# A change to a kernel

A Trainium2 kernel in raw Bass. Each change is traced through the code before it is run; then its result is given, and at the end why.

## The inputs

From the reference program:

~~~python
kernel_name = 'mk_adaln_d1_jaxref_r4_58890e'
_drawn_inputs = setup_inputs
def setup_inputs(seed: int=0):
    np.random.seed(seed)
    _w = jnp.asarray
    def _L0_attn_setup():
        import jax, jax.numpy as jnp
        import numpy as np
        B, T, EMB, HEADS = (4, 512, 256, 16)
        CHUNK = EMB // HEADS
        key = jax.random.key(seed)
        kx, kq, kk, kv, ku = jax.random.split(key, 5)
        s = CHUNK ** (-0.5)
        return {'x': jax.random.normal(kx, (B, T, EMB), jnp.float32), 'Wq': jax.random.normal(kq, (CHUNK, CHUNK), jnp.float32) * s, 'Wk': jax.random.normal(kk, (CHUNK, CHUNK), jnp.float32) * s, 'Wv': jax.random.normal(kv, (CHUNK, CHUNK), jnp.float32) * s, 'Wu': jax.random.normal(ku, (EMB, EMB), jnp.float32) * EMB ** (-0.5), 'bu': jnp.zeros((EMB,), jnp.float32)}
    _L0_attn_in = _L0_attn_setup()
    def _L0_ffn_setup():
        import jax, jax.numpy as jnp
        import numpy as np
        E = 16
        K = 4
        NG = 4
        TG = 2
        SCALE = 2.5
        NORM_TOPK = True
        H = 256
        I = 128
        SH_I = I * 2
        B, S = (2, 512)
        key = jax.random.key(seed)
        ks = jax.random.split(key, 9)
        def w(k, shape, fan_in):
            return jax.random.normal(k, shape, jnp.float32) * (1.0 / np.sqrt(fan_in))
        return {'hidden_states': jax.random.normal(ks[0], (B, S, H), jnp.float32), 'gate_w': w(ks[1], (E, H), H), 'gate_bias': jnp.zeros((E,), jnp.float32), 'Wg': w(ks[2], (E, I, H), H), 'Wu': w(ks[3], (E, I, H), H), 'Wd': w(ks[4], (E, H, I), I), 'Ws_g': w(ks[5], (SH_I, H), H), 'Ws_u': w(ks[6], (SH_I, H), H), 'Ws_d': w(ks[7], (H, SH_I), SH_I)}
    _L0_ffn_in = _L0_ffn_setup()
    _L0_c = _w((lambda *s: np.random.randn(*s).astype(np.float32) * 0.05)(1, 256))
    _L0_wmod = _w((lambda *s: np.random.randn(*s).astype(np.float32) * 0.05)(256, 6 * 256) * 256 ** (-0.5))
    _d = {'L0_attn_x': _L0_attn_in['x'], 'L0_attn_Wq': _L0_attn_in['Wq'], 'L0_attn_Wk': _L0_attn_in['Wk'], 'L0_attn_Wv': _L0_attn_in['Wv'], 'L0_attn_Wu': _L0_attn_in['Wu'], 'L0_attn_bu': _L0_attn_in['bu'], 'L0_ffn_gate_w': _L0_ffn_in['gate_w'], 'L0_ffn_gate_bias': _L0_ffn_in['gate_bias'], 'L0_ffn_Wg': _L0_ffn_in['Wg'], 'L0_ffn_Wu': _L0_ffn_in['Wu'], 'L0_ffn_Wd': _L0_ffn_in['Wd'], 'L0_ffn_Ws_g': _L0_ffn_in['Ws_g'], 'L0_ffn_Ws_u': _L0_ffn_in['Ws_u'], 'L0_ffn_Ws_d': _L0_ffn_in['Ws_d'], 'L0_c': _L0_c, 'L0_wmod': _L0_wmod}
    _x0 = _d['L0_attn_x']
    _d['L0_attn_x'] = jax.random.normal(jax.random.fold_in(jax.random.key(seed), 1), (1, 4096, 256), dtype=_x0.dtype)
    del _x0
    return _d
def setup_inputs(seed=0):
    import zlib
    import numpy as np
    out = dict(_drawn_inputs(seed))
    spreads = {'L0_attn_bu': (0.0, 0.1), 'L0_ffn_gate_bias': (0.0, 0.1)}
    factors = {}
    for name, (base, spread) in spreads.items():
        noise = np.random.default_rng([zlib.crc32(name.encode()), seed]).standard_normal(out[name].shape)
        drawn = base * np.exp(spread * noise) if base else spread * noise
        out[name] = jnp.asarray(drawn.astype(out[name].dtype))
    for name, factor in factors.items():
        out[name] = (out[name] * factor).astype(out[name].dtype)
    return out
~~~

## The kernel

This version passes the check below. Parts that the changes do not touch are left out, as marked.

~~~python
from contextlib import ExitStack
import concourse.bass as bass
from concourse import mybir
F32 = mybir.dt.float32
F32R = mybir.dt.float32r
BF16 = mybir.dt.bfloat16
I32 = mybir.dt.int32
ALU = mybir.AluOpType
ACT = mybir.ActivationFunctionType
AX_X = mybir.AxisListType.X
P = 128
T = 4096
# ... lines 13 to 17 left out
BW = 512
NB = T // BW
# ... lines 20 to 34 left out
I = 128
# ... lines 36 to 42 left out
def row_of_ones(eng, t, slot, g):
    row = RG * g + ROWS
    return eng.dma_start(t["K"][slot][row:row + 1, :, :].rearrange("a p (m n) -> a (p m) n", n=BW).bitcast(F32),
                         t["ones"][0:1, :].unsqueeze(1).broadcast_to([1, HG // 2 * NB, BW]))
def load_k(eng, t, d, G, c0, c1, which):
    for ab in range(2):
        for part in range(3):
            load_k_part(eng, t, d, G, ab, part, c0, c1, which)
def load_k_part(eng, t, d, G, ab, part, c0, c1, which):
    rows = d["ks"][part % 2, HG * C * G:HG * C * (G + 1), c0:c1]
    r0 = RG * ab + C * part
    eng.dma_start(t["K"][G % 2][r0:r0 + C, :, c0:c1].bitcast(F32),
                  rows.rearrange("(p g c) n -> g c p n", g=2, c=C)[ab]).then_inc(which, 16)
def load_q(eng, t, d, n):
    G, j = BLOCKS[n]
    for ab in range(2):
        for part in range(3):
            rows = d["qs"][part // 2, HG * C * G:HG * C * (G + 1), j * BW:(j + 1) * BW]
# ... lines 61 to 63 left out
def prepare(nc, t, d):
    with ExitStack() as ctx:
        def sb(name, shape, dt):
            return ctx.enter_context(nc.sbuf_tensor(name, shape, dt))
        def sem(name):
            return ctx.enter_context(nc.semaphore(name))
# ... lines 70 to 80 left out
        V = t["V"]
# ... lines 82 to 102 left out
        s_pool, s_const, s_dve = sem("pool_chain"), sem("constants"), sem("dve_chain")
# ... lines 104 to 111 left out
        with nc.Block() as block:
            @block.sync
            def _(sp):
# ... lines 115 to 153 left out
            def _(pool):
# ... lines 155 to 168 left out
                pool.memset(half[:, :], -0.5).then_inc(s_const, 1)
                pool.wait_ge(s_const, 1)
# ... lines 171 to 179 left out
                link(pool.memset(t["idh"][:, :, :], 0.0))
                select(t["idh"][:, 0, :], ALU.not_equal, 1.0, 0, [[-1, P]], 1)
                select(t["idh"][:, 1, :], ALU.not_equal, 1.0, RG, [[-1, P]], 1)
                select(t["idh"][:, 1, :], ALU.not_equal, 1.0, -RG, [[-1, P]], 1)
                power(2)
                link(pool.memset(t["maskh"][:, 0, :], 0.0))
                select(t["maskh"][:, 0, :], ALU.is_ge, MASKED, 0, [[-1, P]], 1)
# ... lines 187 to 190 left out
                link(pool.tensor_tensor(t["maskh"][:, 1, :], swap[:, 0, :], swap[:, 1, :], ALU.add))
                power(3)
            @block.vector
            def _(dve):
# ... lines 195 to 199 left out
                dve.wait_ge(s_const, 1)
# ... lines 201 to 273 left out
            def _(act):
# ... lines 275 to 286 left out
                    for i in range(2):
                        ins = act.activation(
                            V[:, :, 2 * e + i, :].rearrange("p g (a c) -> p g a c", c=VC)[:, :, :, 0:C],
                            vps[:, i * D:(i + 1) * D].rearrange("p (g a c) -> p g a c", g=NG4, c=C), ACT.Copy)
                    ins.then_inc(s_vc, 1)
                act.wait_ge(s_v1, 1)
                modulated(0)
                for c, (b, s, w) in enumerate(chunks):
                    if s == 0 and w == 0 and b + 1 < NB:
                        modulated(b + 1)
                    act.wait_ge(s_qk, c + 1)
                    if c >= PR:
                        act.wait_ge(s_store[c % PR], 16 * (c // PR))
                    act.activation(hl[:, c % PR, 0, :], qk[c % QKR][:, :], ACT.Copy).then_inc(s_hi, 1)
                    if s == 0:
                        values(c)
            @block.tensor
            def _(pe):
                def columns(j0, j1):
                    for j in range(j0, j1):
                        for s in range(NS):
                            ins = pe.matmul(modp[:, j:j + 1], wmod[:, s, j * P:(j + 1) * P], scol[:, s:s + 1],
                                            start=(s == 0), stop=(s == NS - 1))
                    return ins
                pe.wait_ge(s_silu, 1)
                pe.wait_ge(s_wm, 16)
                columns(0, 4).then_inc(s_modp, 1)
                pe.wait_ge(s_const, 1)
                pe.wait_ge(s_wbd, 1)
                def turn(b):
                    pe.wait_ge(s_xn, TPB * (b + 1))
                    for s in range(NS):
                        if b:
                            pe.wait_ge(s_hT, NS * (b - 1) + s + 1)
                        for i in range(TPB):
                            ins = pe.transpose(tp[s][:, i * P:(i + 1) * P],
                                               xn[:, b % 2, i, s * P:(s + 1) * P], t["identf"][:, :])
                        ins.then_inc(s_tp, 1)
                def values(e):
                    if e:
                        pe.wait_ge(s_vc, e)
                    for i in range(2):
                        n = 2 * e + i
                        for s in range(NS):
                            ins = pe.matmul(vps[:, i * D + s * P:i * D + (s + 1) * P],
                                            hT[:, n // TPB, s, n % TPB * P:(n % TPB + 1) * P],
                                            wbd[:, 2, :], start=True, stop=True)
                    ins.then_inc(s_vp, 1)
                def gate_columns():
                    pe.wait_ge(s_wm2, 16)
                    pe.wait_ge(s_mod, 1)
                    pe.wait_ge(s_wide, 1)
                    for s in range(NS):
                        pe.matmul(tp[1][:, :], scolb[:, s, :], wmod[:, s, 3 * D:5 * D], start=(s == 0),
                                  stop=(s == NS - 1))
                    for s in range(NS):
                        pe.matmul(tp[0][:, 0:D], scolb[:, s, :], wmod[:, s, 5 * D:6 * D], start=(s == 0),
                                  stop=(s == NS - 1))
                    for s in range(NS):
                        ins = pe.matmul(modp[0:1, 16:16 + D], scol[:, s:s + 1], wmod[:, s, 2 * D:3 * D],
                                        start=(s == 0), stop=(s == NS - 1))
                    ins.then_inc(s_modp, 1)
                turn(0)
                for c, (b, s, w) in enumerate(chunks):
                    if s == 0 and w == 0:
                        if b + 1 < NB:
                            turn(b + 1)
                        pe.wait_ge(s_hT, 2 * b + 2)
                    if s == 1 and b == 1 and w == 0:
                        gate_columns()
                    if c >= QKR:
                        pe.wait_ge(s_lo, c - QKR + 1)
                    pe.matmul(qk[c % QKR][:, :], wbd[:, w, :], hT[:, b, s, :],
                              start=True, stop=True).then_inc(s_qk, 1)
                    if s == 0:
                        values(c)
                pe.wait_ge(s_mod, 2)
                pe.matmul(modp[:, :], ones1[:, :], grow[:, :], start=True, stop=True).then_inc(s_bc, 1)
PAIRS = HG // 2
QR = 6
# ... lines 367 to 372 stand in the diff
        return wide + narrow
    return wide[:2] + [k for pair in zip(narrow, wide[2:]) for k in pair] + wide[2 + len(narrow):]
BLOCKS = [(G, j) for G in range(NG4) for j in (range(NB) if G % 2 == 0 else range(NB - 1, -1, -1))]
STEPS = [(G, j, k) for G, j in BLOCKS for k in key_order(j)]
FIRST = [i for i, step in enumerate(STEPS) if i == 0 or STEPS[i - 1][:2] != step[:2]]
LAST = [i - 1 for i in FIRST[1:]] + [len(STEPS) - 1]
NUMBER = {gj: n for n, gj in enumerate(BLOCKS)}
PIECES = ((0, BW), (BW, 4 * BW), (4 * BW, T))
def query_start(j, k):
    return max(0, k - TPB * j) * P
def halves(s):
    c0 = query_start(*STEPS[s][1:])
    return [(max(c0, h), h + BW // 2) for h in (0, BW // 2) if c0 < h + BW // 2]
PIECES_BEFORE = [sum(len(halves(i)) for i in range(s)) for s in range(len(STEPS) + 1)]
DIAGONALS_BEFORE = [sum(k >= TPB * j for G, j, k in STEPS[:s]) for s in range(len(STEPS) + 1)]
def attention_order():
    jobs = []
    for n, (G, j) in enumerate(BLOCKS):
        own = [(n, p, r, c, BW if c < j else (r + 1) * P) for r in range(TPB) for c in range(j + 1)
               for p in range(PAIRS)]
        jobs += [(x, i == 0, i == len(own) - 1) for i, x in enumerate(own)]
    upto = [sum(PAIRS * TPB * (j + 1) for G, j in BLOCKS[:n + 1]) for n in range(len(BLOCKS))]
    marks = [(FIRST[n] - 3.0, upto[n]) for n in range(len(BLOCKS)) if n <= NB or n >= 3 * NB]
    def target(now):
        for (s0, c0), (s1, c1) in zip(marks, marks[1:]):
            if now < s1:
                return c0 + (c1 - c0) * max(0.0, now - s0) / (s1 - s0)
        return marks[-1][1]
    pieces = [(s, h) for s in range(len(STEPS)) for h in range(len(halves(s)))]
    events, turned, closed = [], [], []
    ring, sent, asked, weighed = [0], [0], [0], [0]
    def ask(finished):
        while asked[0] < min(len(BLOCKS), finished + QR):
            events.append(("Q", asked[0]))
            asked[0] += 1
    def scores(now, most=len(jobs)):
        until = sent[0] + most
        while sent[0] < min(until, len(jobs)) and target(now) >= sent[0] + 1 - 1e-6:
            x, first, last = jobs[sent[0]]
            if x[0] >= asked[0]:
                return
            events.append(("S", (ring[0], x, first)))
            ring[0] += 1
            sent[0] += 1
            if last:
                events.append(("NM", x[0]))
                turned.append((now + 1.0, x[0]))
    def closing(now):
        before = len(events)
        while turned and turned[0][0] <= now:
            n = turned.pop(0)[1]
            events.extend([("MT", (ring[0], n)), ("M", n)])
            ring[0] += 1
        while closed and closed[0][0] <= now:
            events.append(("YO", (ring[0], closed.pop(0)[1])))
            ring[0] += 1
        return 1 if len(events) > before and now >= FIRST[NB] else len(jobs)
    def weigh(now, upto_piece):
        while weighed[0] < upto_piece:
            s, h = pieces[weighed[0]]
            events.append(("PV", (s, h)))
            weighed[0] += 1
            if s in LAST and h == len(halves(s)) - 1:
                events.append(("OD", LAST.index(s)))
                closed.append((now + 2.0, LAST.index(s)))
    cut_at = [s for n, (G, j) in enumerate(BLOCKS) for s in range(FIRST[n] + 9, FIRST[n] + TPB * (j + 1) - 2, 5)]
    cut_at = cut_at[:3 * U]
    assert len(cut_at) == 3 * U
    asked[0] = 3
    scores(0)
    closing(1.0)
    ask(0)
    for s, (G, j, k) in enumerate(STEPS):
        if 0 <= s - 16 < 6:
            events.append(("K", (1, s - 16, None)))
        for G2 in (2, 3):
            first = LAST[NUMBER[(G2 - 2, 7 if G2 == 2 else 0)]] + 4
            if 0 <= s - first < 6:
                events.append(("K", (G2, s - first, None)))
        if s % 4 == 1 and 0 <= s // 4 - 6 < FILLS:
# ... lines 453 to 474 left out
def attend(nc, t, d):
    with ExitStack() as ctx:
        def sb(name, shape, dt):
            return ctx.enter_context(nc.sbuf_tensor(name, shape, dt))
        def sem(name):
            return ctx.enter_context(nc.semaphore("at_" + name))
        t["K"].append(sb("K1", [P, PAIRS, T], F32R))
        K, Q = t["K"], t["Q"]
        V, idh, maskh = t["V"], t["idh"], t["maskh"]
# ... lines 484 to 492 left out
        S = [ctx.enter_context(nc.psum_tensor(f"S{i}", [P, 2, BW], F32)) for i in range(S_RING)]
# ... lines 494 to 496 left out
        s_k = [None] + [sem(f"k{G}_in") for G in range(1, NG4)]
        s_q = t["s_q"]
        s_m = [sem(f"m_in{i}") for i in range(2)]
        s_ones, s_zero = t["s_ones"], sem("o_zero")
        s_full, s_free, s_nm = sem("s_full"), sem("s_free"), sem("nm_full")
        s_st, s_exp, s_pv, s_od, s_y = sem("st_full"), sem("exp_done"), sem("pv_done"), sem("od_done"), sem("y_chain")
        s_tri = sem("triangle_cleared")
        s_pad, s_pads = sem("pad_made"), sem("pads_out")
        s_wl, s_wp, s_ws = sem("w_in"), sem("w_parts"), sem("w_out")
        events = attention_order()
        ring_of = {(kind, e[1]): e[0] for kind, e in events if kind in ("MT", "YO")}
        def needs(eng):
            reached = {}
            def need(name, which, value):
                if value > reached.get(name, 0):
                    reached[name] = value
                    eng.wait_ge(which, value)
            return need
        def units_before(n):
            return HG * (LAST[n] + 1)
        with nc.Block() as block:
            @block.sync
            def _(sp):
                need = needs(sp)
                for g in range(2):
                    row_of_ones(sp, t, 1, g).then_inc(s_ones[1], 16)
                for kind, e in events:
                    if kind == "K":
                        G, i, _ = e
                        if G > 1:
                            need("st", s_st, HG * (TPB * NB * (NB + 1) // 2) * (G - 1))
                        load_k_part(sp, t, d, G, i // 3, i % 3, 0, T, s_k[G])
                    elif kind == "Q":
                        if e >= QR:
                            need("st", s_st, units_before(e - QR))
                        load_q(sp, t, d, e)
                    elif kind == "M":
                        need("free", s_free, ring_of[("MT", e)] + 1)
                        for ab in range(2):
                            row = RG * ab + ROWS
                            sp.dma_start(
                                Q[row:row + 1, e % QR, :, :].rearrange("a p (r q) -> a (p r) q", q=P).bitcast(F32),
                                mrow[PAIRS * TPB * ab:PAIRS * TPB * (ab + 1), e % 2, :].bitcast(F32)
                            ).then_inc(s_m[e % 2], 16)
                    elif kind == "PF":
                        need("pad", s_pad, 2)
                        c0 = NG * (e % TPB)
                        sp.dma_start(d["lists"][e * P:(e + 1) * P, :], pad[:, c0:c0 + XW]).then_inc(s_pads, 16)
                    elif kind == "WL":
                        need("wp", s_wp, 3 * e)
                        sp.dma_start(wraw[:, :], d["wcat"][e // 3][:, e % 3 * D:e % 3 * D + D]).then_inc(s_wl, 16)
                    elif kind == "WS":
                        need("wp", s_wp, 3 * e + 3)
                        for i, name in enumerate(("whi", "wlo")):
                            sp.dma_start(d[name][e // 3][:, e % 3 * D:e % 3 * D + D], wcut[:, i, :].bitcast(F32)
                                         ).then_inc(s_ws, 16)
                need("ws", s_ws, 32 * 3 * U)
                need("pads", s_pads, 16 * FILLS)
            @block.gpsimd
            def _(pool):
                need = needs(pool)
                pool.memset(pad[:, 0:D + E], 0.0).then_inc(s_pad, 1)
                pool.iota(pad[:, D + E:D + E + TPB * NG], [[P, TPB], [0, NG]], base=2 * T, channel_multiplier=1,
                          allow_small_or_imprecise_dtypes=True).then_inc(s_pad, 1)
                for kind, e in events:
                    if kind == "WP":
                        need("wl", s_wl, 16 * (e + 1))
                        need("ws", s_ws, 32 * e)
                        if e % 3 == 2:
                            pool.tensor_tensor(wraw[:, :], wraw[:, :], t["gbB"][:, :], ALU.mult).then_inc(s_wp, 1)
                            need("wp", s_wp, 3 * e + 1)
                        pool.tensor_copy(wcut[:, 0, :], wraw[:, :]).then_inc(s_wp, 1 + (e % 3 < 2))
                        need("wp", s_wp, 3 * e + 2)
                        pool.tensor_tensor(wcut[:, 1, :], wraw[:, :], wcut[:, 0, :], ALU.subtract).then_inc(s_wp, 1)
                    elif kind == "ST" and e[1] == 1:
                        s = e[0]
                        G, j, k = STEPS[s]
                        if k >= TPB * j:
                            c0 = query_start(j, k)
                            need("exp", s_exp, HG * (s + 1))
                            tri = prob[:, s % NP, :, c0:c0 + P]
                            pool.affine_select(out=tri, in_=tri, compare_op=ALU.is_ge, fill=0.0, base=0,
                                               pattern=[[0, HG], [1, P]], channel_multiplier=-1).then_inc(s_tri, 1)
# ... lines 580 to 585 stand in the diff
                        G, j = BLOCKS[n]
                        if first:
                            need(f"q{n % QR}", s_q[n % QR], 16 * 6 * (n // QR + 1))
                            if G:
                                need(f"k{G}", s_k[G], 16 * 6)
                        if G == 0:
                            i = 0 if c == 0 else 1 if c < 4 else 2
                            need(f"piece{i}", s_piece[i], 16 * 6)
                        need("free", s_free, slot - S_RING + 1)
                        out = S[slot % S_RING]
                        diag = c == j
                        for ab in range(2):
                            g = slice(RG * ab, RG * ab + ROWS)
                            ins = pe.matmul(out[:, ab, 0:w], Q[g, n % QR, p, r * P:(r + 1) * P],
                                            K[G % 2][g, p, c * BW:c * BW + w], start=True, stop=not diag)
                        if diag:
                            for h in range(2):
                                for ab in range(2):
                                    g = slice(RG * ab, RG * (ab + 1))
                                    ins = pe.matmul(out[:, ab, r * P:(r + 1) * P], idh[g, h, :], maskh[g, h, :],
                                                    start=False, stop=h == 1)
                        ins.then_inc(s_full, 1)
                    elif kind == "ST":
                        s, p = e
                        G, j, k = STEPS[s]
                        n = NUMBER[(G, j)]
                        if s in FIRST and p == 0:
                            need(f"m{n % 2}", s_m[n % 2], 16 * 2 * (n // 2 + 1))
                            need(f"ones{G % 2}", s_ones[G % 2], 16 * 2)
                        u = HG * s + 2 * p
                        need("exp", s_exp, u - ST_BANKS + 2)
                        c0 = query_start(j, k)
                        for ab in range(2):
                            g = slice(RG * ab, RG * ab + SROWS)
                            pe.matmul(ST[(u + ab) % ST_BANKS][:, c0:BW], K[G % 2][g, p, k * P:(k + 1) * P],
                                      Q[g, n % QR, p, c0:BW], start=True, stop=True).then_inc(s_st, 1)
                    elif kind == "PV":
                        s, h = e
                        G, j, k = STEPS[s]
                        if s in FIRST:
                            need("zero", s_zero, 1)
                            need("od", s_od, NUMBER[(G, j)])
                        if k >= TPB * j:
                            need("tri", s_tri, DIAGONALS_BEFORE[s + 1])
                        else:
                            need("exp", s_exp, HG * (s + 1))
                        c0, c1 = halves(s)[h]
                        for a in range(HG):
                            ins = pe.matmul(O[32 * a:32 * a + VC, c0:c1], V[:, G, k, VC * a:VC * (a + 1)],
                                            prob[:, s % NP, a, c0:c1], start=s in FIRST and h == 0,
                                            stop=s in LAST, tile_position=(0, 32 * a),
                                            skip_group_check=True)
                        ins.then_inc(s_pv, 1)
                    elif kind == "MT":
                        slot, n = e
                        need("nm", s_nm, n + 1)
# ... lines 642 to 647 stand in the diff
                        need("free", s_free, slot - S_RING + 1)
                        for i in range(TPB):
                            ins = pe.transpose(S[slot % S_RING][:, 0, i * P:(i + 1) * P],
                                               od[:, n % 2, i * P:(i + 1) * P], t["identf"][:, :])
                        ins.then_inc(s_full, 1)
            @block.scalar
            def _(act):
                need = needs(act)
                for kind, e in events:
                    if kind == "ST":
                        s, p = e
                        G, j, k = STEPS[s]
                        c0 = query_start(j, k)
                        if s >= NP:
                            need("pv", s_pv, PIECES_BEFORE[s - NP + 1])
                        for ab in range(2):
                            u = HG * s + 2 * p + ab
                            need("st", s_st, u + 1)
                            act.activation(prob[:, s % NP, 2 * p + ab, c0:BW], ST[u % ST_BANKS][:, c0:BW],
                                           ACT.Exp).then_inc(s_exp, 1)
                    elif kind == "OD":
                        need("pv", s_pv, PIECES_BEFORE[LAST[e] + 1])
                        if e >= 2:
                            need("full", s_full, ring_of[("YO", e - 2)] + 1)
                        act.activation(od[:, e % 2, :], O[:, :], ACT.Copy).then_inc(s_od, 1)
            @block.vector
            def _(dve):
                need = needs(dve)
                dve.memset(O[:, :], 0.0).then_inc(s_zero, 1)
                for kind, e in events:
                    if kind == "S":
                        slot, (n, p, r, c, w), first = e
                        need("full", s_full, slot + 1)
                        if first and n >= 2:
                            need("nm", s_nm, n - 1)
                        a, step = TPB * p + r, PAIRS * TPB
                        dve.tensor_reduce(mx[:, n % 2, a:a + step + 1:step, c], S[slot % S_RING][:, :, 0:w],
                                          AX_X, ALU.max).then_inc(s_free, 1)
                    elif kind == "NM":
                        need("free", s_free, slot + 1)
                        if e >= 2:
                            need("full", s_full, ring_of[("MT", e - 2)] + 1)
                        dve.tensor_reduce(nm[:, e % 2, :], mx[:, e % 2, :, 0:BLOCKS[e][1] + 1], AX_X, ALU.max,
                                          negate=True).then_inc(s_nm, 1)
                    elif kind == "MT":
                        slot_m, n = e
                        need("full", s_full, slot_m + 1)
                        if n >= 2:
                            need(f"m{n % 2}", s_m[n % 2], 16 * 2 * (n // 2))
                        dve.tensor_copy(mrow[:, n % 2, :], S[slot_m % S_RING][0:HG * TPB, 0, 0:P]
                                        ).then_inc(s_free, 1)
                    elif kind == "YO":
                        slot_y, n = e
                        G, j = BLOCKS[n]
                        need("full", s_full, slot_y + 1)
                        m = S[slot_y % S_RING][:, 0, :].rearrange("p (i a c) -> p i a c", i=TPB, c=32)
                        dve.reciprocal(rl[:, n % 2, :, :], m[:, :, :, C]).then_inc(s_y, 1)
                        need("y", s_y, n + 1)
                        dve.tensor_tensor(
                            t["y"][:, TPB * j:TPB * j + TPB, HG * C * G:HG * C * (G + 1)].rearrange(
                                "p i (a c) -> p i a c", c=C), m[:, :, :, 0:C],
                            rl[:, n % 2, :, :].unsqueeze(3).broadcast_to([P, TPB, HG, C]),
                            ALU.mult).then_inc(s_free, 1)
def project(nc, t, d, whole):
    with ExitStack() as ctx:
        def sb(name, shape, dt):
            return ctx.enter_context(nc.sbuf_tensor(name, shape, dt))
        def sem(name):
            return whole.enter_context(nc.semaphore(name))
        wu = sb("wu", [P, NS, D], F32)
        gwT = sb("gwT", [P, NS, E], F32)
        yT = sb("yT", [P, NS, BW], F32)
        h2 = sb("h2", [P, 2, NS, BW], F32)
        stats = sb("stats2", [P, 2, TPB, 6], F32)
        mv = sb("mv2", [P, 2, TPB, 2], F32)
        ve = sb("ve2", [P, 2, TPB], F32)
        rstd = sb("rstd2", [P, 2, TPB], F32)
        down = sb("minus_mean", [P, 2, TPB], F32)
        half = sb("half2", [P, TPB], F32)
        r = t["routing"]
# ... lines 728 to 730 left out
        gl = [ctx.enter_context(nc.psum_tensor(f"gl{i}", [P, BW], F32)) for i in range(2)]
# ... lines 732 to 738 left out
        s_gl, s_sig, s_mask, s_place = sem("gl"), sem("sigmoid"), sem("chosen"), sem("place")
# ... lines 740 to 742 left out
        s_const, s_xm, s_mul = sem("route_constants"), sem("x_normed"), sem("x_scaled")
        xe = t["xe"]
        STEPS = NB + 4
# ... lines 746 to 761 left out
        def scalar(act):
# ... lines 763 to 771 left out
            def sigmoid(g):
                act.wait_ge(s_gl, g + 1)
                act.activation(r["scores"][g], gl[g][:, 0:QT * E].rearrange("p (a n) -> p a n", n=E),
# ... lines 775 to 799 left out
        def gpsimd(pool):
# ... lines 801 to 812 left out
            link(pool.memset(r["every"], 1.0))
            link(pool.tensor_copy(r["earlier"], r["every"]))
            link(pool.affine_select(out=r["earlier"], in_=r["earlier"], compare_op=ALU.is_gt, fill=0.0,
# ... lines 816 to 823 left out
            pool.memset(r["carry"][:, 0, :], 0.0).then_inc(s_const, 1)
# ... lines 825 to 842 left out
        def vector(dve):
# ... lines 844 to 852 left out
            def route(steps):
                for _ in range(steps if routing["left"] else 0):
# ... lines 855 to 867 left out
                    dve.tensor_tensor(x, x, pj[i][:, :].rearrange("p (a n) -> p a n", a=2),
                                      ALU.add).then_inc(s_x1r, 1)
                    route(3)
                dve.wait_ge(s_x1r, 2 * b + 2)
                for i in range(TPB):
                    dve.bn_stats(stats[:, b % 2, i, :], x_of(b)[:, i, :]).then_inc(s_dve, 1)
                    n[0] += 1
                    route(2)
                dve.wait_ge(s_dve, n[0])
                for i in range(TPB):
                    ins = dve.bn_aggr(mv[:, b % 2, i, :], stats[:, b % 2, i, :])
                link(ins)
                dve.tensor_scalar(ve[:, b % 2, :], mv[:, b % 2, :, 1], EPS, None, ALU.add).then_inc(s_ve, 1)
            def modulated(b):
                rows = xe[:, TPB * b:TPB * b + TPB, 0:D]
                if b == 0:
                    dve.wait_ge(s_const, 1)
                dve.wait_ge(s_xm, TPB * (b + 1))
                dve.tensor_tensor(rows, rows, t["modB"][:, 1, :].unsqueeze(1).broadcast_to([P, TPB, D]),
                                  ALU.mult).then_inc(s_mul, 1)
                route(5)
                dve.wait_ge(s_mul, b + 1)
                dve.tensor_tensor(rows, rows, t["modB"][:, 0, :].unsqueeze(1).broadcast_to([P, TPB, D]),
                                  ALU.add).then_inc(s_xn, 1)
                route(5)
            def routed():
                dve.wait_ge(s_sig, 1)
                dve.wait_ge(s_bias, 16)
                yield from choose(dve, t, 0, s_mask)
                dve.wait_ge(s_place, 1)
                yield from place_rows(dve, t, 0, gl[0][:, QT * E:QT * (E + 2 * NG)])
            for k in range(STEPS):
                if 0 <= k - 1 < NB:
                    residual(k - 1)
                if 0 <= k - 2 < NB:
                    modulated(k - 2)
                if k == 7:
                    routing["left"] = routed()
            route(6 * NT)
            dve.nop().then_inc(s_rows, 1)
        def tensor(pe):
            def turn(b):
                for s in range(NS):
                    if b >= 1:
                        pe.wait_ge(s_yT, NS * (b - 1) + s + 1)
                    for i in range(TPB):
                        ins = pe.transpose(tpy[s][:, i * P:(i + 1) * P],
                                           t["y"][:, TPB * b + i, s * P:(s + 1) * P], t["identf"][:, :])
                    ins.then_inc(s_tpy, 1)
            def proj(b):
                pe.wait_ge(s_yT, NS * (b + 1))
                for i in range(TPB):
                    if b >= 1 and i % 2 == 0:
                        pe.wait_ge(s_x1r, 2 * (b - 1) + i // 2 + 1)
                    for s in range(NS):
                        ins = pe.matmul(pj[i // 2][:, (i % 2) * D:(i % 2 + 1) * D],
                                        yT[:, s, i * P:(i + 1) * P], wu[:, s, :],
                                        start=(s == 0), stop=(s == NS - 1))
                    if i % 2:
                        ins.then_inc(s_pj, 1)
            def normed(b):
                pe.wait_ge(s_xn, b + 1)
                for s in range(NS):
                    if b >= 1:
                        pe.wait_ge(s_h2, NS * (b - 1) + s + 1)
                    for i in range(TPB):
                        ins = pe.transpose(tpx[s][:, i * P:(i + 1) * P],
                                           xe[:, TPB * b + i, s * P:(s + 1) * P], t["identf"][:, :])
                    ins.then_inc(s_tpx, 1)
            def logits(b):
                pe.wait_ge(s_h2, NS * (b + 1))
                for i in range(TPB):
                    m = b % 4 * TPB + i
                    for s in range(NS):
                        ins = pe.matmul(gl[b // 4][:, m * E:(m + 1) * E],
                                        h2[:, b % 2, s, i * P:(i + 1) * P], gwT[:, s, :],
                                        start=(s == 0), stop=(s == NS - 1))
                if b % 4 == 3:
                    ins.then_inc(s_gl, 1)
            for k in range(STEPS):
# ... lines 948 to 956 stand in the diff
                    normed(k - 3)
                if 0 <= k - 4 < NB:
                    logits(k - 4)
                if k == 8:
                    pe.wait_ge(s_mask, 1)
                    count_places(pe, t, 0, gl[0][:, QT * E:QT * (E + 2 * NG)]).then_inc(s_place, 1)
    return sync, scalar, gpsimd, vector, tensor
QT = 4 * TPB
def routing_space(buf):
    sizes = (("sc0", QT * E), ("sc1", QT * E), ("sfc", QT * E), ("left", QT * E), ("earlier", P), ("every", P),
             ("first_row", QT * NG), ("chosen0", QT * NG), ("chosen1", QT * NG), ("gs", QT * NG), ("grank", QT * NG),
             ("gtmp", QT * NG), ("place", QT * NG), ("top", QT * 8), ("wsum", QT), ("both", QT), ("later", QT),
             ("carry", 3 * NG), ("bias", E), ("steps8", NB), ("upto4", NG * NG), ("tile_no", NTILES),
             ("tile_16", NTILES), ("ntile", NG), ("cum", NG), ("skip", NTILES), ("row_f", NTILES))
    r, at = {}, 0
    for name, n in sizes:
        r[name] = buf[:, at:at + n]
        at += n
    assert at <= EPG * BW
    for name in ("sc0", "sc1", "sfc", "left"):
        r[name] = r[name].rearrange("p (t e) -> p t e", e=E)
    for name in ("first_row", "chosen0", "chosen1", "gs", "grank", "gtmp", "place", "upto4", "carry"):
        r[name] = r[name].rearrange("p (t e) -> p t e", e=NG)
    r["top"] = r["top"].rearrange("p (t k) -> p t k", k=8)
    r["scores"], r["chosen"] = [r["sc0"], r["sc1"]], [r["chosen0"], r["chosen1"]]
    flat = r["sfc"].rearrange("p t e -> p (t e)")
    r["past"] = flat[:, 0:NTILES * NG].rearrange("p (t e) -> p t e", e=NG)
    r["over"] = flat[:, NTILES * NG:NTILES * NG + NG * NB].rearrange("p (e n) -> p e n", n=NB)
    r["all_g"] = flat[:, NTILES * NG + NG * NB:NTILES * NG + NG * NB + NTILES]
    return r
def choose(dve, t, g, s_mask):
    r = t["routing"]
    score, mask, grank, gtmp, gs = r["scores"][g], r["chosen"][g], r["grank"], r["gtmp"], r["gs"]
    sfc, left, top, wsum = r["sfc"], r["left"], r["top"], r["wsum"]
    for i in range(NG):
        ins = dve.memset(grank[:, :, i:i + 1], float(NG - 1 - i))
    yield ins
    yield dve.tensor_tensor(sfc, score, r["bias"].unsqueeze(1).broadcast_to([P, QT, E]), ALU.add)
    g4 = sfc.rearrange("p t (g k) -> p t g k", k=E // NG)
    twos = sfc.rearrange("p t (m k) -> p t m k", k=2)
    big, small = left[:, :, 0:2 * NG], left[:, :, 2 * NG:4 * NG]
    dve.tensor_tensor(big, twos[:, :, :, 0], twos[:, :, :, 1], ALU.max)
    yield dve.tensor_tensor(small, twos[:, :, :, 0], twos[:, :, :, 1], ALU.min)
    big, small = (v.rearrange("p t (g k) -> p t g k", k=2) for v in (big, small))
    dve.tensor_tensor(gs, big[:, :, :, 0], big[:, :, :, 1], ALU.max)
    dve.tensor_tensor(gtmp, big[:, :, :, 0], big[:, :, :, 1], ALU.min)
    yield dve.tensor_tensor(top[:, :, 0:NG], small[:, :, :, 0], small[:, :, :, 1], ALU.max)
    yield dve.tensor_tensor(gtmp, gtmp, top[:, :, 0:NG], ALU.max)
    yield dve.tensor_tensor(gs, gs, gtmp, ALU.add)
    for k in range(1, NG):
        m = NG - k
        yield dve.tensor_tensor(gtmp[:, :, 0:m], gs[:, :, 0:m], gs[:, :, k:NG], ALU.is_ge)
        yield dve.tensor_tensor(grank[:, :, k:NG], grank[:, :, k:NG], gtmp[:, :, 0:m], ALU.add)
        yield dve.tensor_tensor(grank[:, :, 0:m], grank[:, :, 0:m], gtmp[:, :, 0:m], ALU.subtract)
    dve.tensor_scalar(mask, grank, float(TG) - 0.5, None, ALU.is_lt).then_inc(s_mask, 1)
    dve.wait_ge(s_mask, 1)
    yield dve.tensor_tensor(g4, g4, mask.unsqueeze(3).broadcast_to([P, QT, NG, E // NG]), ALU.mult)
    yield dve.tensor_scalar(gtmp, mask, -1.0, -MASKED, ALU.add, ALU.mult)
    yield dve.tensor_tensor(g4, g4, gtmp.unsqueeze(3).broadcast_to([P, QT, NG, E // NG]), ALU.add)
    for i in range(QT):
        ins = dve.max(top[:, i, :], sfc[:, i, :])
    yield ins
    yield dve.memset(top[:, :, TOPK:8], MASKED)
    for i in range(QT):
        ins = dve.match_replace(left[:, i, :], top[:, i, :], sfc[:, i, :], MASKED)
    yield ins
    yield dve.tensor_tensor(left, sfc, left, ALU.is_gt)
    yield dve.tensor_tensor(score, score, left, ALU.mult)
    yield dve.tensor_reduce(wsum, score, AX_X, ALU.add)
    yield dve.tensor_scalar(wsum, wsum, 1e-20, None, ALU.add)
    yield dve.reciprocal(wsum, wsum)
    yield dve.tensor_scalar(wsum, wsum, RSCALE, None, ALU.mult)
    xe = t["xe"][:, g * QT:(g + 1) * QT, :]
    dve.tensor_tensor(xe[:, :, D:D + E], score, wsum.unsqueeze(2).broadcast_to([P, QT, E]), ALU.mult)
    slots = xe[:, :, D + E:XW]
    yield dve.tensor_copy(slots[:, :, 0], t["token2"][:, g * QT:(g + 1) * QT])
    for k in range(1, NG):
        yield dve.tensor_tensor(slots[:, :, k], slots[:, :, k - 1], mask[:, :, k - 1], ALU.add)
def count_places(pe, t, g, out):
    r = t["routing"]
    mask = r["chosen"][g].rearrange("p t e -> p (t e)")
    pe.matmul(out[:, 0:QT * NG], r["earlier"], mask, start=True, stop=True)
    return pe.matmul(out[:, QT * NG:2 * QT * NG], r["every"], mask, start=False, stop=True, skip_group_check=True)
def place_rows(dve, t, g, counted):
    r = t["routing"]
    place, both, later = r["place"], r["both"], r["later"]
# ... lines 1043 to 1096 left out
def experts(nc, t, d, project_sync, project_scalar, project_gpsimd, project_vector, project_tensor):
    jobs = [("S", b) for b in range(FIRST_S)] + [("R", r) for r in range(NTILES)] \
        + [("S", b) for b in range(FIRST_S, NB)]
    job_of = {job: q for q, job in enumerate(jobs)}
    items, ends = [], []
    for q, (kind, x) in enumerate(jobs):
        n = 2 if kind == "S" else EPG
# ... lines 1104 to 1107 left out
    weighed_at = {("R", q + 1): 1 if jobs[q][0] == "S" else 2 for q in range(len(jobs) - 1) if jobs[q + 1][0] == "R"}
# ... lines 1109 to 1120 left out
    with ExitStack() as ctx:
        def sb(name, shape, dt):
            return ctx.enter_context(nc.sbuf_tensor(name, shape, dt))
        def sem(name):
            return ctx.enter_context(nc.semaphore("ex_" + name))
# ... lines 1126 to 1144 left out
        slot = sb("slot", [P, 2, TPB], F32)
# ... lines 1146 to 1169 left out
        with nc.Block() as block:
            @block.sync
            def _(sp):
# ... lines 1173 to 1232 left out
            def _(pool):
# ... lines 1234 to 1281 left out
            def _(pe):
                project_tensor(pe)
                need = needs(pe)
                def turn(q):
# ... lines 1286 to 1289 left out
                    for half in range(NS):
                        for i in range(TPB):
                            rows = xe[:, TPB * x + i, :] if kind == "S" else xs[:, i, :]
# ... lines 1293 to 1362 left out
            def _(act):
# ... lines 1364 to 1401 left out
            def _(dve):
# ... lines 1403 to 1412 left out
                def slots(r):
                    need("xs", s_xs, 16 * (r + 1))
                    need("slot", s_slot, r)
# ... lines 1416 to 1421 left out
                    dve.tensor_reduce(slot[:, r % 2, :], pick[:, :, :], AX_X, ALU.add).then_inc(s_slot, 1)
                    need("slot", s_slot, r + 1)
                    if r >= 4:
                        need("sc", s_sc, 16 * TPB * (r - 3))
                    dve.tensor_copy(idt[:, r % 4, :], slot[:, r % 2, :]).then_inc(s_idt, 1)
                def begin(b):
                    rows = xe[:, TPB * b:TPB * b + TPB, 0:D]
                    need("tp", s_tp, written[("T", job_of[("S", b)])])
# ... lines 1430 to 1435 left out
                def take(q):
                    kind, x = jobs[q]
                    need("tp", s_tp, written[("B", q)])
                    if kind == "S":
# ... lines 1440 to 1445 left out
                def combine(h):
                    rows = xe[:, 2 * h:2 * h + 2, 0:D]
                    need("tpf", s_tpf, use_of[("B", job_of[("S", h // 2)])] + 1)
# ... lines 1449 to 1470 left out
                for it, (q, k, last) in enumerate(items):
                    kind, x = jobs[q]
                    if kind == "S" and k == 0:
# ... lines 1474 to 1499 left out
def build(nc, d):
    with ExitStack() as ctx:
        def sb(c, name, shape, dt):
            return c.enter_context(nc.sbuf_tensor(name, shape, dt))
# ... lines 1504 to 1513 left out
        with ExitStack() as mid:
            t["gab"] = sb(mid, "gab", [P, 2 * D], F32)
            t["modB"] = sb(mid, "modB", [P, 2, D], F32)
            with ExitStack() as early:
                t["idh"] = sb(early, "idh", [P, 2, P], BF16)
                t["maskh"] = sb(early, "maskh", [P, 2, P], BF16)
# ... lines 1520 to 1532 left out
            for name, shape, dt in (("token2", [P, NT], F32), ("rows", [P, NT, TG], I32), ("group4", [P, NG], F32),
                                    ("tile_g", [P, NTILES], F32), ("tile_unit", [P, NTILES], I32),
                                    ("tile_row", [P, NTILES], I32), ("tile_cw", [P, NTILES], I32)):
                t[name] = ctx.enter_context(nc.sbuf_tensor(name, shape, dt, side="right"))
# ... lines 1537 to 1541 left out
def kernel(**inputs):
# ... lines 1543 to 1547 left out
        both = _np.concatenate([w, s.reshape(2, I, D)], axis=0)
# ... lines 1549 to 1559 left out
    d = {k[3:]: nc.dram_tensor(k, v.shape, mybir.dt.from_np(v.dtype), kind="ExternalInput").ap()
# ... lines 1561 to 1574 left out
~~~

## The check

Each version is built for the chip and then run in the instruction-level simulator with its race detector on. The run must end, and the outputs must be finite and agree with the reference within bounds. A version can fail by a data race, a semaphore race, a deadlock, NaN or inf, wrong values, a read of memory that it has not written, or a refusal by the build. The simulator fills memory that was never written with NaN and refuses most reads of bytes that still belong to an earlier tile.

## Change 1, to the kernel above

~~~diff
--- before.py
+++ after.py
@@ -367,6 +367,7 @@
 NP = 4
 ST_BANKS = 3
 S_RING = 2
+BUSY = 12
 def key_order(j):
     wide, narrow = list(range(TPB * j + 1)), list(range(TPB * j + 1, TPB * (j + 1)))
     if j == 0:
@@ -580,6 +581,10 @@
             @block.tensor
             def _(pe):
                 need = needs(pe)
+                spare = maskh[:, :, :].rearrange("p h n -> p (h n)")
+                def keep_busy(out, times):
+                    for _ in range(times):
+                        pe.matmul(out, idh[:, 0, :], spare[:, 0:out.shape[-1]], start=True, stop=True)
                 for kind, e in events:
                     if kind == "S":
                         slot, (n, p, r, c, w), first = e
@@ -642,6 +647,8 @@
                         need("free", s_free, slot - S_RING + 1)
                         pe.transpose(S[slot % S_RING][0:HG * TPB, 0, 0:P], nm[:, n % 2, :],
                                      t["identf"][:, :]).then_inc(s_full, 1)
+                        if n < NB:
+                            keep_busy(S[slot % S_RING][:, 1, 0:2 * P], BUSY)
                     elif kind == "YO":
                         slot, n = e
                         need("od", s_od, n + 1)
@@ -948,9 +955,11 @@
                 if k < NB:
                     turn(k)
                 if k == 1:
+                    pe.wait_ge(s_const, 1)
+                    for _ in range(BUSY):
+                        pe.matmul(gl[1][:, 0:P], r["every"], r["earlier"], start=True, stop=True)
                     pe.wait_ge(s_wus, NS)
                     pe.wait_ge(s_gw, 16)
-                    pe.wait_ge(s_const, 1)
                 if 0 <= k - 1 < NB:
                     proj(k - 1)
                 if 0 <= k - 3 < NB:
~~~

### Trace

1. The diff, hunk by hunk.
   - Hunk 1 adds the constant `BUSY = 12`.
   - Hunk 2, in `attend`'s PE block, adds `spare`, a `[P, 256]` view of `maskh` (BF16), and `keep_busy(out, times)`, which issues matmuls with stationary `idh[:, 0, :]` and moving `spare`.
   - Hunk 3, in event "MT", adds 12 matmuls into `S[slot % S_RING][:, 1, 0:2 * P]` when `n < NB` (8). They carry no semaphore.
   - Hunk 4, in `project`'s PE part at `k == 1`, moves `pe.wait_ge(s_const, 1)` ahead of the `s_wus` and `s_gw` waits. It adds 12 matmuls of `r["every"]` and `r["earlier"]` into `gl[1][:, 0:P]`.

2. Shapes of `keep_busy`. `idh` and `maskh` are both `[P, 2, P]` BF16. The out slice is `[128, 256]`, so `out.shape[-1]` = 256 and `spare[:, 0:256]` is the whole tile. K = 128, M = 128, N = 256, which is 1 KiB of fp32 per partition and inside one bank. Operands are in SBUF and the output is in PSUM, so TensorE may run it.

3. Are all read bytes written? `pool.memset(t["idh"][:, :, :], 0.0)` covers `idh`. `memset(t["maskh"][:, 0, :])` and the `tensor_tensor` into `t["maskh"][:, 1, :]` cover both halves of `maskh` on 128 partitions. These run in `prepare`'s own block. The unchanged diagonal matmuls in `attend` read the same tiles. Both tiles belong to `early`, in `mid`.

4. Which banks? `S` is `[P, 2, BW]` F32, 4 KiB, so index 0 and index 1 are two banks. `S` takes 4 banks, `ST` 3 and `O` 1, totalling 8. The MT transpose writes index 0 and the filler writes index 1.

5. Does the filler collide with a DVE read? The transpose increments `s_full` before the filler runs, so DVE may read at once. That read is `S[slot_m % S_RING][0:HG * TPB, 0, 0:P]`, index 0 only: a different bank. The preceding occupant of index 1 is slot-2, read by `tensor_reduce(... S[...][:, :, 0:w])`. For slot 10, the PE first does `need("free", s_free, 9)`, and nine increments mean slots 0 to 8 are consumed; slot 8 is that occupant. The wait precedes the transpose, and so the filler. Closed by the `need("free", ...)` line.

6. The next occupant, slot 12: its score matmuls write both banks from the same PE. They wait for `s_free` 11, which says MT's copy is done but nothing about the filler. The Trainium skill states that MATMULs start and complete in program order, so the filler lands first. DVE reads after `s_full` 13, set by slot 12's last matmul, hence after the filler too. If w is 128, the stale filler columns 128 to 255 lie outside `0:w`. If slot 12 is a "YO", its readers touch index 0 only.

7. Do different row tiles meet in index 1? The filler uses all 128 rows, so it shares the array with no concurrent row tile. The earlier ab = 1 tile was drained through slot 8's `s_free`; the later one follows a full-array matmul in order.

8. Written bits. The filler's `start=True` clears index 1's bank. Is a group open there? Each "S" event issues its whole group, diagonal parts included, before another event, and the filler sits in its own ring slot. `O`, whose group does stay open over steps, is another bank. The next score matmul has `start=True`, so no filler value is added.

9. Counts: `s_full` still gets one increment per slot, so DVE's `slot + 1` waits hold.

10. `project`, `k == 1`: are `every` and `earlier` ready? Pool runs `link(pool.memset(r["every"], 1.0))`, then the linked copy and `affine_select`, and later the `carry` memset with `then_inc(s_const, 1)`. `link`'s body is left out. The moved `wait_ge(s_const, 1)` stands before the fillers, and it is the same wait that `count_places` relied on for these operands. Each is `[P, 128]`, and N = 128 fits the bank.

11. Can the reordered waits lock? Before the change the PE met all three waits at this point with no increment in between, and it still signals nothing between them. Whatever `s_wus` needed from `turn(0)` and `turn(1)` has been issued already. No new cycle.

12. `gl[1]`: its next printed writer is `logits(4)` at k = 8, with `start=(s == 0)` on the same queue. That clears the bank's written bits and overwrites each group's 16 columns. The sigmoid waits `s_gl >= g + 1`, so 2 for g = 1, signalled after b = 7. At k = 1, `gl[0]` is untouched and `place_rows` uses `gl[0]` only. `attend`'s PSUM use ended with its block. Lines 728-730 are left out; the printed lines show no other user of `gl[1]` this early. Columns 0 to 127 are fully rewritten by m = 0 to 7.

13. Weighing: nothing fails in the printed lines. The riskiest new access is the unsignalled write to `S[...][:, 1, 0:256]`, closed ahead by `need("free", s_free, slot - S_RING + 1)` and behind by in-order PE completion before the next `s_full`. The forecast is that the version passes.

Verdict before the run: it passes the check (chance of passing: 93 in 100).

### Result

The version passed the check. It also gave the right result on a Trainium2 chip.

## Why change 1 passed

A near version failed with a data race:

~~~text
PsumBankConflict: PSUM bank conflict (core 0): DVE READ(S0) and the earlier PE WRITE(S0) both use PSUM bank 0, partitions 0-31, and nothing orders them: the earlier instruction is PE instruction #182 and engine DVE is only synchronized with PE instructions through #181.
Prior Instruction I-2187 :  PE Matmult out=[dt.float32@S0_set+128:[[1024, 128], [1, 256]]] in=[dt.bfloat16@maskh_set:[[256, 128], [1, 256]], dt.bfloat16@idh_set:[[256, 128], [1, 128]]] start_tensor_calc=True stop_tensor_calc=True tile_size=(128, 128) tile_position=(0, 0) 
[cut]
~~~

From that version to this one:

~~~diff
--- before.py
+++ after.py
@@ -611,6 +611,4 @@
                                                     start=False, stop=h == 1)
                         ins.then_inc(s_full, 1)
-                        if G == 0 and w < BW:
-                            keep_busy(out[:, 0, w:min(BW, w + 2 * P)], 1)
                     elif kind == "ST":
                         s, p = e
~~~

The easiest place to break is the filler after the MT transpose. It is issued after `then_inc(s_full, 1)`, so DVE may already be reading that slot. The destination saves it: `S[slot % S_RING][:, 1, 0:2 * P]` lies in the second 2 KiB bank, while DVE's copy reads `S[slot_m % S_RING][0:HG * TPB, 0, 0:P]`, the first. Earlier readers of the second bank are finished by `need("free", s_free, slot - S_RING + 1)`. Later readers wait for a later `s_full`, and the PSUM and TensorE pages say matmuls complete in program order, so the filler has landed by then.

The near version had the same helper after a score group's increment, aimed at `out[:, 0, w:min(BW, w + 2 * P)]`. The message shows PE #182 writing `S0_set+128` over 256 columns, which fits w = 128, while DVE is synchronized only through #181. DVE's read, likely the `tensor_reduce` over `[:, :, 0:w]`, uses other columns but the same bank. The deciding rule is stated by the message and the PSUM page: two engines on one bank and quadrant need an order, even at disjoint columns. Removing those two lines leaves no filler in a bank that DVE may be reading.

The trace in hindsight. The forecast was right. Step 5 decided it: the filler follows the `s_full` increment but writes index 1 while DVE reads index 0, and `need("free", ...)` orders the older reads. Step 6 closed the far side by in-order PE completion. The counts hold: `s_free` 9 before slot 10, `s_full` 13 for slot 12, and `gl[1]` first rewritten by `logits(4)` at k = 8. Step 4's bank total and step 12's claim about other users rest partly on left-out declarations, and step 10 on the unseen body of `link`. The pass settles these for the simulator, and the chip run gave the right result.

To carry over. When filler matmuls without a semaphore are added after the increment that releases a PSUM slot, check that their bank, not just their columns, is one the released engine does not touch, and that earlier and later readers of that bank are ordered around them.
